# A change to a kernel

A Trainium2 kernel in Tile for eight cores. Each change is traced through the code before it is run; then its result is given, and at the end why.

## The inputs

From the reference program:

~~~python
kernel_name = 'mk_prb_d1_jaxref_r8_4c99b2'
~~~

The reference program's inputs, by name, type and shape, before any split over the cores:

~~~text
L0_attn_x: bfloat16 [8, 512, 128]
L0_attn_ln_w: bfloat16 [128]
L0_attn_ln_b: bfloat16 [128]
L0_attn_uv_w: bfloat16 [640, 128]
L0_attn_uv_b: bfloat16 [640]
L0_attn_gamma: bfloat16 [2, 128]
L0_attn_beta: bfloat16 [2, 128]
L0_attn_w: bfloat16 [127]
L0_attn_o_w: bfloat16 [128, 256]
L0_attn_o_b: bfloat16 [128]
L0_ffn_W_router: bfloat16 [128, 8]
L0_ffn_W_up: bfloat16 [8, 128, 512]
L0_ffn_W_down: bfloat16 [8, 512, 128]
L0_ffn_W_sh_up: bfloat16 [128, 512]
L0_ffn_W_sh_down: bfloat16 [512, 128]
~~~

## The kernel

This version passes the check below.

~~~python
import numpy as np
import ml_dtypes
import concourse.bass as bass
from concourse import mybir
BF = mybir.dt.bfloat16
F32 = mybir.dt.float32
ACT = mybir.ActivationFunctionType
ALU = mybir.AluOpType
ALL8 = ("core_a", "core_b", "hbm")
INV_FREQ = (
    "0000803fe5cf933fd5b0aa3f501cc53fa99ee33ff46c034096c4174044422f40c2624a4021b6694061f1864061d49b4000f3b340"
    "58cdcf4055f7ef40e68d0a4100002041dfc338410a5d5541646376412a438e413148a441bcb5bd41d612db4172fbfc41d5111242"
    "b9ad284279c94242c0ef604257e0814295fa95426031ad420000c842d6f4e642265a05431efe1943f4d331433e5a4d432b236d43"
    "c5eb8843271d9e434a96b64327d9d243d87bf343d8950c446d5822443b793b44b77d584400007a4406599044b0b0a644a67dc044"
    "f148de4467580045fb351445b7262b4571a44545dc3b6445b8c78345672d98454ebbaf4588eeca458957ea45934e0746"
)
def input_shard_spec():
    return {"L0_attn_x": (ALL8, None, None)}
def host_constants():
    inv = np.frombuffer(bytes.fromhex(INV_FREQ), dtype="<f4")
    pos = np.arange(512, dtype=np.float32)
    ang = (pos[:, None] * inv[None, :]).astype(np.float32).astype(np.float64)
    sin, cos = np.sin(ang).T, np.cos(ang).T
    c = np.concatenate([cos, cos], 0)
    s = np.concatenate([-sin, sin], 0)
    ident = np.eye(128)
    perm = np.roll(np.eye(128), 64, axis=1)
    return np.concatenate([ident, perm, c, s], 1).astype(ml_dtypes.bfloat16)
ENG = mybir.EngineType
def kernel(tc, ins, outs):
    nc = tc.nc
    x = ins["L0_attn_x"]
    out = outs[0]
    w_in = ins["L0_attn_w"]
    const = nc.inline_tensor(host_constants(), name="host_consts")
    rext = nc.dram_tensor("rext", [1024], BF)
    eps = 1e-5
    inv_s = float(1.0 / np.sqrt(128.0))
    with (
        tc.sbuf_pool(name="w", bufs=1) as wp,
        tc.sbuf_pool(name="a", bufs=1) as ap,
        tc.sbuf_pool(name="h", bufs=8) as hp,
        tc.psum_pool(name="pacc", bufs=1) as pacc,
    ):
        pools = {}
        def sb(shape, dt=BF, name=None, pool=ap):
            return pool.tile(shape, dt, name=name)
        def ps(shape, dt=F32, name=None):
            return pools["now"].tile(shape, dt, name=name, tag="w")
        with tc.manual_schedule(engines={ENG.PE, ENG.Activation, ENG.DVE, ENG.Pool, ENG.SP}):
            x_sb = sb([128, 4, 128], name="x_sb")
            nc.sync.dma_start(out=x_sb[:, 0:2, :].rearrange("p c d -> p (c d)"), in_=x[0, 0:256].rearrange("(p c) d -> p (c d)", c=2))
            nc.scalar.dma_start(out=x_sb[:, 2:4, :], in_=x[0, 256:512].rearrange("(c p) d -> p c d", c=2))
            wr = wp.tile([128, 8], BF, name="wr")
            nc.scalar.dma_start(out=wr[:], in_=ins["L0_ffn_W_router"][:, :])
            cols = wp.tile([128, 11], BF, name="cols")
            nc.scalar.dma_start(out=cols[:, 9:10], in_=ins["L0_attn_ln_w"][:].unsqueeze(1))
            nc.gpsimd.dma_start(out=cols[:, 10:11], in_=ins["L0_attn_ln_b"][:].unsqueeze(1))
            nc.scalar.preload_act_table(ACT.Silu)
            cst = wp.tile([128, 1280], BF, name="cst")
            nc.sync.dma_start(out=cst[:, 0:256], in_=const[:, 0:256])
            ident, perm = cst[:, 0:128], cst[:, 128:256]
            uvw = wp.tile([128, 5, 128], BF, name="uvw")
            nc.sync.dma_start(out=uvw[:], in_=ins["L0_attn_uv_w"][:, :].rearrange("(c p) h -> p c h", p=128))
            nc.sync.dma_start(out=cols[:, 0:5].unsqueeze(2), in_=bass.AP(ins["L0_attn_uv_b"], 0, [[1, 128], [128, 5], [1, 1]]), allow_slow_non_contiguous=True)
            nc.sync.dma_start(out=cols[:, 5:7].unsqueeze(2), in_=bass.AP(ins["L0_attn_gamma"], 0, [[1, 128], [128, 2], [1, 1]]), allow_slow_non_contiguous=True)
            nc.sync.dma_start(out=cols[:, 7:9].unsqueeze(2), in_=bass.AP(ins["L0_attn_beta"], 0, [[1, 128], [128, 2], [1, 1]]), allow_slow_non_contiguous=True)
            vb = wp.tile([1, 256], BF, name="vb")
            nc.sync.dma_start(out=vb[:], in_=ins["L0_attn_uv_b"][256:512].unsqueeze(0))
            nc.gpsimd.dma_start(out=rext[0:321].unsqueeze(1), in_=bass.AP(w_in, 0, [[0, 321], [1, 1]]))
            nc.sync.dma_start(out=bass.AP(rext, 321, [[127, 2], [1, 127]]), in_=bass.AP(w_in, 0, [[0, 2], [1, 127]]))
            nc.gpsimd.dma_start(out=rext[575:1024].unsqueeze(1), in_=bass.AP(w_in, 126, [[0, 449], [1, 1]]))
            ow = wp.tile([128, 256], BF, name="ow")
            nc.sync.dma_start(out=ow[:], in_=ins["L0_attn_o_w"][:, :])
            wup = wp.tile([128, 9, 512], BF, name="wup")
            wdn = wp.tile([128, 9, 4, 128], BF, name="wdn")
            nc.sync.dma_start(out=cst[:, 256:1280], in_=const[:, 256:1280])
            nc.sync.dma_start(out=wup[:, 8, :], in_=ins["L0_ffn_W_sh_up"][:, :])
            nc.sync.dma_start(out=wdn[:, 8], in_=ins["L0_ffn_W_sh_down"][:, :].rearrange("(p c) d -> p c d", c=4))
            toep = wp.tile([128, 896], BF, name="toep")
            nc.sync.dma_start(out=toep[:], in_=bass.AP(rext, 0, [[1, 128], [1, 896]]))
            ob = wp.tile([128, 128], BF, name="ob")
            nc.sync.dma_start(out=ob[:], in_=bass.AP(ins["L0_attn_o_b"], 0, [[0, 128], [1, 128]]))
            for g in range(2):
                es = slice(2 * g, 2 * g + 2)
                nc.sync.dma_start(out=wup[:, es, :], in_=ins["L0_ffn_W_up"][es, :, :].rearrange("e d h -> d e h"))
                nc.sync.dma_start(out=wdn[:, es], in_=ins["L0_ffn_W_down"][es, :, :].rearrange("e (p c) d -> p e c d", c=4))
            ones = wp.tile([128, 256], BF, name="ones")
            nc.vector.memset(ones[:], 1.0)
            nones = wp.tile([128, 128], BF, name="nones")
            nc.vector.memset(nones[:], -1.0 / 128.0)
            mhalf = wp.tile([128, 4], F32, name="mhalf")
            nc.vector.memset(mhalf[:], -0.5)
            phalf = wp.tile([128, 4, 2], F32, name="phalf")
            nc.vector.memset(phalf[:], 0.5)
            banks = [pacc.tile([128, 2, 256], F32, name=f"acc{h}") for h in range(2)]
            accs = [b[:].rearrange("p k n -> p (k n)")[:, 0:256].rearrange("p (k n) -> p k n", k=2) for b in banks]
            def warm(n):
                for _ in range(n):
                    nc.tensor.matmul(accs[1], lhsT=ones[:, 0:128], rhs=ones[:], start=True, stop=True)
            early = tc.psum_pool(name="pe", bufs=6)
            pools["now"] = early.__enter__()
            warm(11)
            pxT = ps([128, 4, 128], BF, "pxT")
            for k in range(4):
                nc.tensor.transpose(pxT[:, k, :], x_sb[:, k, :], ident)
            pcm = ps([128, 8], F32, "pcm")
            nc.tensor.matmul(pcm[:], lhsT=nones[:], rhs=wr[:], start=True, stop=True)
            warm(4)
            xT = sb([128, 4, 128], name="xT")
            nc.scalar.copy(xT[:], pxT[:])
            puvb = ps([128, 2, 128], BF, "puvb")
            puv = ps([128, 4, 128], BF, "puv")
            uvT = wp.tile([128, 6, 128], BF, name="uvT")
            st = sb([128, 4, 6], F32, "st")
            mv = sb([128, 4, 2], F32, "mv")
            rr = sb([128, 2, 4], F32, "rr")
            rst = sb([128, 2, 4], F32, "rst")
            vec = wp.tile([128, 2, 11], F32, name="vec")
            cm = sb([128, 2, 8], name="cm", pool=wp)
            def stats(k):
                nc.vector.bn_stats(out=st[:, k, :], in_=x_sb[:, k, :])
            def aggr(k):
                nc.vector.bn_aggr(out=mv[:, k, :], in_=st[:, k, :])
            def var2(h):
                hs = slice(2 * h, 2 * h + 2)
                nc.vector.tensor_scalar(out=rr[:, 1, hs], in0=mv[:, hs, 1], scalar1=1.0 + eps, scalar2=eps * eps, op0=ALU.mult, op1=ALU.add)
                nc.gpsimd.tensor_tensor(out=rst[:, 1, hs], in0=rr[:, 1, hs], in1=mhalf[:, hs], op=ALU.pow)
            stats(0)
            stats(1)
            aggr(0)
            aggr(1)
            var2(0)
            stats(2)
            stats(3)
            aggr(2)
            aggr(3)
            nc.vector.tensor_copy(cm[:, 0, :], pcm[:])
            var2(1)
            nc.vector.tensor_scalar(out=rr[:, 0, :], in0=mv[:, :, 1], scalar1=eps, scalar2=None, op0=ALU.add)
            nc.gpsimd.tensor_tensor(out=rst[:, 0, :], in0=rr[:, 0, :], in1=mhalf[:], op=ALU.pow)
            nc.vector.tensor_tensor(out=cm[:, 1, :], in0=pcm[:], in1=cm[:, 0, :], op=ALU.subtract)
            x2 = sb([128, 4, 128], name="x2")
            px2 = [ps([128, 2, 128], BF, f"px2{h}") for h in range(2)]
            x2T = sb([128, 512], name="x2T")
            pr = ps([128, 48], F32, "pr")
            def x2_part(k):
                nc.vector.tensor_scalar(out=x2[:, k, :], in0=x_sb[:, k, :], scalar1=mv[:, k, 0:1], scalar2=rst[:, 1, k : k + 1], op0=ALU.subtract, op1=ALU.mult)
                nc.tensor.transpose(px2[k // 2][:, k % 2, :], x2[:, k, :], ident)
            def x2T_half(h, eng):
                o = x2T[:, 0:256].rearrange("d (p c) -> d c p", c=2) if h == 0 else x2T[:, 256:512].rearrange("d (c p) -> d c p", c=2)
                i = px2[h][:]
                if eng is nc.scalar:
                    nc.scalar.activation(o, i, ACT.Identity, bias=vec[:, 0, 10:11], scale=vec[:, 0, 9:10])
                else:
                    nc.vector.tensor_scalar(out=o, in0=i, scalar1=vec[:, 0, 9:10], scalar2=vec[:, 0, 10:11], op0=ALU.mult, op1=ALU.add)
            nc.tensor.transpose(puvb[:, 0, :], uvw[:, 4, :], ident)
            nc.tensor.transpose(puvb[:, 1, :], uvw[:, 4, :], perm)
            nc.scalar.copy(uvT[:, 4:6, :], puvb[:])
            for k in range(4):
                for j, r in enumerate((wr[:], cm[:, 0, :], cm[:, 1, :])):
                    nc.tensor.matmul(pr[:, 8 * k : 8 * k + 8], lhsT=xT[:, k, :], rhs=r, start=j == 0, stop=j == 2)
            x2_part(0)
            x2_part(1)
            nc.vector.tensor_copy(vec[:, 0, 9:11], cols[:, 9:11])
            x2T_half(0, nc.scalar)
            for k in range(4):
                nc.tensor.transpose(puv[:, k, :], uvw[:, k, :], ident)
            nc.scalar.copy(uvT[:, 0:4, :], puv[:])
            x2_part(2)
            x2_part(3)
            top = sb([128, 4, 8], F32, "top")
            lg = sb([128, 4, 8], F32, "lg")
            tl = sb([128, 4, 2], F32, "tl")
            nmr = sb([128, 4], F32, "nmr")
            xn = sb([128, 4, 128], name="xn")
            nc.vector.tensor_copy(lg[:], pr[:, 0:32].rearrange("p (k e) -> p k e", k=4))
            nc.tensor.matmul(pr[:, 32:41], lhsT=perm, rhs=cols[:, 0:9], start=True, stop=True)
            warm(4)
            nc.vector.max(out=top[:, 0, :], in_=lg[:, 0, :])
            x2T_half(1, nc.vector)
            nc.vector.scalar_tensor_tensor(out=nmr[:], in0=mv[:, :, 0], scalar=-1.0, in1=rst[:, 0, :], op0=ALU.mult, op1=ALU.mult)
            for k in range(1, 4):
                nc.vector.max(out=top[:, k, :], in_=lg[:, k, :])
            nc.vector.tensor_copy(vec[:, 0, 0:9], cols[:, 0:9])
            nc.vector.tensor_tensor(out=tl[:], in0=top[:, :, 0:2], in1=rst[:, 0, :].unsqueeze(2).to_broadcast([128, 4, 2]), op=ALU.mult)
            def norm(k, eng):
                eng.tensor_scalar(out=xn[:, k, :], in0=x_sb[:, k, :], scalar1=rst[:, 0, k : k + 1], scalar2=nmr[:, k : k + 1], op0=ALU.mult, op1=ALU.add)
            norm(0, nc.gpsimd)
            norm(1, nc.gpsimd)
            nb = sb([128, 2, 512], name="nb")
            pba = [ps([128, 512], F32, "pba0")]
            pxn = ps([128, 4, 128], BF, "pxn")
            pba.append(ps([128, 512], F32, "pba1"))
            po = ps([128, 2, 128], BF, "po")
            for k in range(2):
                nc.tensor.matmul(pba[k][:], lhsT=uvT[:, 4 + k, :], rhs=x2T[:], start=True, stop=True)
            for k in range(2):
                nc.tensor.transpose(po[:, k, :], ow[:, bass.ts(k, 128)], ident)
            th = sb([128, 4, 2], F32, "th")
            nc.scalar.activation(th[:], tl[:], ACT.Tanh, scale=0.5)
            nc.vector.tensor_copy(vec[:, 1, 0:9], pr[:, 32:41])
            for k in range(2):
                nc.scalar.activation(nb[:, k, :], pba[k][:], ACT.Silu, bias=vec[:, k, 4:5])
            gb = sb([128, 2, 4], F32, "gb", wp)
            pb = sb([128, 4, 2], F32, "pb")
            psm = sb([128, 4], F32, "psm")
            pi = sb([128, 4], F32, "pi")
            cw = sb([128, 4, 2], F32, "cw")
            sq = sb([128, 4, 2], F32, "sq")
            m0 = sb([128, 4, 8], F32, "m0")
            m1 = sb([128, 4, 8], F32, "m1")
            sc = sb([128, 4, 8], name="sc")
            ra = [sb([128, 2, 512], name=f"rope{j}") for j in range(2)]
            qk = sb([128, 2, 512], name="qk")
            rope_t = cst[:, 256:1280].rearrange("p (k n) -> p k n", k=2)
            def rope_ts(j, k):
                nc.vector.tensor_scalar(out=ra[j][:, k, :], in0=nb[:, k, :], scalar1=gb[:, k, j : j + 1], scalar2=gb[:, k, 2 + j : 3 + j], op0=ALU.mult, op1=ALU.add)
            def rope_mul(j, eng):
                eng.tensor_tensor(out=ra[j][:], in0=ra[j][:], in1=rope_t, op=ALU.mult)
            def rope_add(j):
                nc.vector.tensor_tensor(out=qk[:, j, :], in0=ra[j][:, 0, :], in1=ra[j][:, 1, :], op=ALU.add)
            def masks(t):
                nc.vector.tensor_tensor(out=(m0, m1)[t][:], in0=lg[:], in1=top[:, :, t : t + 1].to_broadcast([128, 4, 8]), op=ALU.is_equal)
            def scales(h):
                ks = slice(2 * h, 2 * h + 2)
                for t, m in enumerate((m0, m1)):
                    nc.vector.tensor_tensor(out=m[:, ks, :], in0=m[:, ks, :], in1=sq[:, ks, t : t + 1].to_broadcast([128, 2, 8]), op=ALU.mult)
                nc.vector.tensor_tensor(out=sc[:, ks, :], in0=m0[:, ks, :], in1=m1[:, ks, :], op=ALU.add)
            norm(2, nc.vector)
            nc.vector.tensor_scalar(out=pb[:], in0=th[:], scalar1=0.5, scalar2=0.5, op0=ALU.mult, op1=ALU.add)
            norm(3, nc.vector)
            nc.vector.scalar_tensor_tensor(out=psm[:], in0=pb[:, :, 0], scalar=1e-6, in1=pb[:, :, 1], op0=ALU.add, op1=ALU.add)
            nc.vector.tensor_copy(gb[:], vec[:, :, 5:9])
            nc.vector.reciprocal(pi[:], psm[:])
            nc.vector.tensor_scalar(out=gb[:, :, 0:4:2], in0=vec[:, :, 5:9:2], scalar1=inv_s, scalar2=None, op0=ALU.mult)
            nc.vector.tensor_tensor(out=cw[:], in0=pb[:], in1=pi[:].unsqueeze(2).to_broadcast([128, 4, 2]), op=ALU.mult)
            for h in range(2):
                ks = slice(2 * h, 2 * h + 2)
                nc.gpsimd.tensor_tensor(out=sq[:, ks, :], in0=cw[:, ks, :], in1=phalf[:, ks, :], op=ALU.pow)
            for k in range(4):
                nc.tensor.transpose(pxn[:, k, :], xn[:, k, :], ident)
            xnT = sb([128, 512], name="xnT")
            nc.scalar.copy(xnT[:], pxn[:].rearrange("d k p -> d (k p)"))
            owT = wp.tile([128, 2, 128], BF, name="owT")
            nc.vector.tensor_copy(owT[:], po[:])
            rope_ts(0, 0)
            rope_ts(1, 0)
            masks(0)
            masks(1)
            scales(0)
            rope_ts(1, 1)
            rope_ts(0, 1)
            early.__exit__(None, None, None)
            late = tc.psum_pool(name="pl", bufs=3, reuse_waits="tile")
            pools["now"] = late.__enter__()
            v = sb([128, 4, 256], name="v")
            for g in range(2):
                nc.tensor.matmul(banks[g][:], lhsT=ones[0:1, 0:128], rhs=vb[:].unsqueeze(1).to_broadcast([1, 2, 256]), start=True, stop=False)
                for k in range(2):
                    nc.tensor.matmul(banks[g][:, k, :], lhsT=x2T[:, bass.ts(2 * g + k, 128)], rhs=uvT[:, 2:4, :], start=False, stop=k == 1)
                nc.scalar.activation(v[:, 2 * g : 2 * g + 2, :], banks[g][:], ACT.Silu)
            resid = sb([128, 4, 128], F32, "resid")
            uT = sb([128, 2, 512], name="uT")
            def project_u():
                p = ps([128, 2, 512], F32, "pu")
                for k in range(2):
                    nc.tensor.matmul(p[:, k, :], lhsT=uvT[:, k, :], rhs=x2T[:], start=True, stop=True)
                return p
            def act_u(p):
                for k in range(2):
                    nc.scalar.activation(uT[:, k, :], p[:, k, :], ACT.Silu, bias=vec[:, 0, k : k + 1])
            def down(acc, hh, e, cols=(0, 1), start=False, last=False):
                for cs in ((0, 1), (2, 3)):
                    for j, t in enumerate(cols):
                        for c in cs:
                            nc.tensor.matmul(acc[:, j, :], lhsT=hh[:, c, 128 * t : 128 * t + 128], rhs=wdn[:, e, c, :], start=start and j + c == 0, stop=last and j == len(cols) - 1 and c == 3)
            scT = sb([8, 512], name="scT")
            scb = sb([128, 8, 512], name="scb")
            xe = sb([128, 8, 512], name="xe")
            def scales_T(h, step):
                if step == 0:
                    for k in range(2):
                        nc.tensor.matmul(banks[0][0:8, h, bass.ts(k, 128)], lhsT=sc[:, 2 * h + k, :], rhs=ident, start=True, stop=True)
                else:
                    nc.scalar.copy(scT[:, 256 * h : 256 * h + 256], banks[0][0:8, h, :])
            def spread(h):
                for e in range(2):
                    nc.tensor.matmul(banks[1 - h][:, e, :], lhsT=ident[0:8, e : e + 1].to_broadcast([8, 128]), rhs=scT[:, 256 * h : 256 * h + 256], start=True, stop=True)
            def X01(h):
                cs = slice(256 * h, 256 * h + 256)
                for e in range(2):
                    nc.vector.tensor_tensor(out=xe[:, e, cs], in0=xnT[:, cs], in1=banks[1 - h][:, e, :], op=ALU.mult)
            kT = sb([128, 4, 512], name="kT")
            g_ = sb([128, 2, 512], name="g_")
            mines = [sb([128, 2, 128], name="mine0")] + [sb([128, 1, 128], name=f"mine{h}") for h in (1, 2)]
            residb = sb([128, 1, 128], F32, "residb")
            units = [(0, 0, 256), (1, 0, 256), (0, 256, 256), (1, 256, 256)] + [(e, 0, 256) for e in range(2, 8)]
            units += [(e, 256, 256) for e in range(2, 6)] + [(e, t, 128) for t in (256, 384) for e in (6, 7)]
            units += [(8, 0, 256), (8, 256, 256)]
            hhs = {}
            pas = []
            def U(i, later=False, act=True, dummies=0, parts=(slice(0, 4),)):
                e, t0, n = units[i]
                p = ps([128, 4, n], F32, "pup")
                r = hp.tile([128, 4, n], BF, name="r", tag="r")
                hh = hp.tile([128, 4, n], BF, name="hh", tag="hh")
                for _ in range(dummies):
                    nc.tensor.matmul(p[:, 0, :], lhsT=ones[:, 0:128], rhs=ones[:, 0:n], start=True, stop=True)
                for c in range(4):
                    nc.tensor.matmul(p[:, c, :], lhsT=wup[:, e, c:512:4], rhs=xe[:, e, t0 : t0 + n] if e < 8 else xnT[:, t0 : t0 + n], start=True, stop=True)
                hhs[i] = hh
                def square(eng=nc.vector, part=None):
                    for cs in parts if part is None else parts[part : part + 1]:
                        if eng is None:
                            nc.scalar.activation(r[:, cs, :], p[:, cs, :], ACT.Relu)
                        else:
                            eng.tensor_tensor(out=hh[:, cs, :], in0=r[:, cs, :], in1=r[:, cs, :], op=ALU.mult)
                if act:
                    square(None)
                if not later:
                    square()
                return square
            def D(i, acc=None, cols=None, **kw):
                e, t0, n = units[i]
                down(accs[t0 // 256] if acc is None else acc, hhs[i], e, range(n // 128) if cols is None else cols, **kw)
            pqs = []
            def PS(g):
                p = ps([128, 2, 512], F32, "pq")
                for k in range(2):
                    nc.tensor.matmul(p[:, k, :], lhsT=qk[:, 1, bass.ts(2 * g + k, 128)], rhs=qk[:, 0, :], start=True, stop=True)
                b = hp.tile([128, 2, 512], BF, name="bk", tag="r")
                for k in range(2):
                    c = 2 * g + k
                    nc.vector.tensor_tensor(out=b[:, k, :], in0=p[:, k, :], in1=toep[:, 128 * c : 128 * c + 512][:, ::-1], op=ALU.add)
                pqs.append(b)
            rks = {}
            def PK(g, eng, step):
                if step == 0:
                    rks[g] = hp.tile([128, 2, 512], BF, name="rk", tag="r")
                    nc.scalar.activation(rks[g][:], pqs[g][:], ACT.Relu)
                else:
                    eng.tensor_tensor(out=kT[:, 2 * g : 2 * g + 2, :], in0=rks[g][:], in1=rks[g][:], op=ALU.mult)
            def A(c, es=(0, 1)):
                if c == 0:
                    pas.append(ps([128, 2, 512], F32, "pa"))
                for e in es:
                    nc.tensor.matmul(pas[0][:, e, :], lhsT=v[:, c, bass.ts(e, 128)], rhs=kT[:, c, :], start=c == 0, stop=c == 3)
            as_ = sb([128, 2, 512], name="as_")
            def G(step):
                if step == 0:
                    nc.scalar.copy(as_[:], pas[0][:])
                else:
                    nc.vector.tensor_tensor(out=g_[:], in0=as_[:], in1=uT[:], op=ALU.mult)
            def O(h, acc, cols=(0, 1)):
                for j, t in enumerate(cols):
                    for e in range(2):
                        g = g_[:, e, t:256:2] if h == 0 else g_[:, e, 256 + 128 * t : 384 + 128 * t]
                        nc.tensor.matmul(acc[:, j, :], lhsT=g, rhs=owT[:, e, :], start=False, stop=False)
            def X(e):
                nc.gpsimd.tensor_tensor(out=xe[:, e, :], in0=xnT[:], in1=scb[:, e, :], op=ALU.mult)
            def add(o, a, b):
                nc.vector.tensor_tensor(out=o, in0=a, in1=b, op=ALU.add)
            rope_mul(1, nc.gpsimd)
            scales(1)
            sq18 = U(18, later=True, act=False)
            scales_T(0, 0)
            scales_T(0, 1)
            sq18(None)
            sq19 = U(19, later=True, act=False)
            spread(0)
            scales_T(1, 0)
            scales_T(1, 1)
            for e in range(2, 8):
                nc.sync.dma_start(out=scb[:, e, :], in_=scT[e : e + 1, :].unsqueeze(1).to_broadcast([1, 128, 512]))
            for g in range(2, 4):
                es = slice(2 * g, 2 * g + 2)
                nc.sync.dma_start(out=wup[:, es, :], in_=ins["L0_ffn_W_up"][es, :, :].rearrange("e d h -> d e h"))
                nc.sync.dma_start(out=wdn[:, es], in_=ins["L0_ffn_W_down"][es, :, :].rearrange("e (p c) d -> p e c d", c=4))
            sq19(None)
            X01(0)
            rope_mul(0, nc.vector)
            sq0 = U(0, later=True, dummies=4)
            spread(1)
            rope_add(0)
            rope_add(1)
            X01(1)
            sq18(nc.gpsimd)
            sq19(nc.gpsimd)
            for e in range(2, 8):
                X(e)
            for a, b in ((x_sb[:], xn[:]), (resid[:], ob[:].unsqueeze(1).to_broadcast([128, 4, 128]))):
                nc.gpsimd.tensor_tensor(out=resid[:], in0=a, in1=b, op=ALU.add)
            sq1 = U(1, later=True)
            PS(0)
            sq0()
            sq1()
            U(2)
            PK(0, nc.vector, 0)
            PK(0, nc.vector, 1)
            D(18, start=True)
            PS(1)
            U(3)
            act_u(project_u())
            PK(1, nc.vector, 0)
            PK(1, nc.vector, 1)
            D(0)
            D(1)
            D(19, start=True)
            A(0)
            A(1)
            D(2)
            U(4)
            D(3)
            U(5)
            A(2)
            A(3)
            G(0)
            G(1)
            D(4)
            U(6)
            D(5)
            U(7)
            for i in range(8, 13):
                square = U(i, later=True)
                if i == 8:
                    O(0, accs[0])
                    O(1, accs[1], (0,))
                D(i - 2, last=i - 2 == 9)
                if i == 11:
                    add(mines[0][:], accs[0], resid[:, 0:2, :])
                square()
            U(13)
            D(11)
            U(14)
            U(15)
            D(12)
            U(16)
            D(13, accs[1], (0,))
            square = U(17, later=True, parts=(slice(0, 2), slice(2, 4)))
            D(14, accs[1])
            D(15, accs[1], last=True)
            add(mines[1][:], accs[1][:, 0:1, :], resid[:, 2:3, :])
            square(part=0)
            square(part=1)
            add(residb[:], accs[1][:, 1:2, :], resid[:, 3:4, :])
            D(13, accs[0], (1,), start=True)
            O(1, accs[0], (1,))
            D(16, accs[0])
            D(17, accs[0], last=True)
            add(mines[2][:], accs[0][:, 0:1, :], residb[:])
            late.__exit__(None, None, None)
        spans = (
            (0, 256, mines[0][:], nc.sync),
            (256, 384, mines[1][:], nc.sync),
            (384, 448, mines[2][0:64], nc.scalar),
            (448, 512, mines[2][64:128], nc.sync),
        )
        got = [ap.tile([128, (b - a) // 16 * 128], BF, name=f"got{a}") for a, b, _, _ in spans]
        with tc.collective(replica_groups=[list(range(8))], shared_outs=[g[:] for g in got], sems=len(spans)) as cc:
            for j, (_, _, src, _) in enumerate(spans):
                cc.remote_dma_broadcast_einops(got[j][:], src.rearrange("p c d -> p (c d)"), remote_sem=cc.sems[j], repeat="R (q c) f -> S (R q) (c f)", sizes={"q": 16})
            for j in range(len(spans)):
                cc.wait_inc(cc.sems[j], 16, acquire=[got[j][:]])
        for j, (a, b, _, queue) in enumerate(spans):
            queue.dma_start(out=out[:, a:b, :].rearrange("r (q c) d -> r q (c d)", q=16), in_=got[j][:])
~~~

## The check

Each version is built for the chip and then run in the instruction-level simulator with its race detector on. The run must end, and the outputs must be finite and agree with the reference within bounds. A version can fail by a data race, a semaphore race, a deadlock, NaN or inf, wrong values, a read of memory that it has not written, or a refusal by the build. The simulator fills memory that was never written with NaN and refuses most reads of bytes that still belong to an earlier tile. Tile gives a tile its slot at its first write; tiles of one tag take their slots in the order in which the code first writes them, while other ready work may be reordered; a deadlock over slots is found when the kernel is built.

## Change 1, to the kernel above

~~~diff
--- before.py
+++ after.py
@@ -1,3 +1,4 @@
+import re
 import numpy as np
 import ml_dtypes
 import concourse.bass as bass
@@ -77,14 +78,20 @@
             nc.sync.dma_start(out=cst[:, 256:1280], in_=const[:, 256:1280])
             nc.sync.dma_start(out=wup[:, 8, :], in_=ins["L0_ffn_W_sh_up"][:, :])
             nc.sync.dma_start(out=wdn[:, 8], in_=ins["L0_ffn_W_sh_down"][:, :].rearrange("(p c) d -> p c d", c=4))
+            def load_up(g):
+                es = slice(2 * g, 2 * g + 2)
+                nc.sync.dma_start(out=wup[:, es, :], in_=ins["L0_ffn_W_up"][es, :, :].rearrange("e d h -> d e h"))
+            def load_down(g):
+                es = slice(2 * g, 2 * g + 2)
+                nc.sync.dma_start(out=wdn[:, es], in_=ins["L0_ffn_W_down"][es, :, :].rearrange("e (p c) d -> p e c d", c=4))
+            load_up(0)
             toep = wp.tile([128, 896], BF, name="toep")
             nc.sync.dma_start(out=toep[:], in_=bass.AP(rext, 0, [[1, 128], [1, 896]]))
             ob = wp.tile([128, 128], BF, name="ob")
             nc.sync.dma_start(out=ob[:], in_=bass.AP(ins["L0_attn_o_b"], 0, [[0, 128], [1, 128]]))
-            for g in range(2):
-                es = slice(2 * g, 2 * g + 2)
-                nc.sync.dma_start(out=wup[:, es, :], in_=ins["L0_ffn_W_up"][es, :, :].rearrange("e d h -> d e h"))
-                nc.sync.dma_start(out=wdn[:, es], in_=ins["L0_ffn_W_down"][es, :, :].rearrange("e (p c) d -> p e c d", c=4))
+            load_down(0)
+            load_up(1)
+            load_down(1)
             ones = wp.tile([128, 256], BF, name="ones")
             nc.vector.memset(ones[:], 1.0)
             nones = wp.tile([128, 128], BF, name="nones")
@@ -176,7 +183,8 @@
             xn = sb([128, 4, 128], name="xn")
             nc.vector.tensor_copy(lg[:], pr[:, 0:32].rearrange("p (k e) -> p k e", k=4))
             nc.tensor.matmul(pr[:, 32:41], lhsT=perm, rhs=cols[:, 0:9], start=True, stop=True)
-            warm(4)
+            for g in range(2):
+                nc.tensor.matmul(banks[g][:], lhsT=ones[0:1, 0:128], rhs=vb[:].unsqueeze(1).to_broadcast([1, 2, 256]), start=True, stop=False)
             nc.vector.max(out=top[:, 0, :], in_=lg[:, 0, :])
             x2T_half(1, nc.vector)
             nc.vector.scalar_tensor_tensor(out=nmr[:], in0=mv[:, :, 0], scalar=-1.0, in1=rst[:, 0, :], op0=ALU.mult, op1=ALU.mult)
@@ -252,203 +260,155 @@
             rope_ts(1, 1)
             rope_ts(0, 1)
             early.__exit__(None, None, None)
-            late = tc.psum_pool(name="pl", bufs=3, reuse_waits="tile")
+            late = tc.psum_pool(name="pl", bufs=1, reuse_waits="tile")
             pools["now"] = late.__enter__()
             v = sb([128, 4, 256], name="v")
             for g in range(2):
-                nc.tensor.matmul(banks[g][:], lhsT=ones[0:1, 0:128], rhs=vb[:].unsqueeze(1).to_broadcast([1, 2, 256]), start=True, stop=False)
                 for k in range(2):
                     nc.tensor.matmul(banks[g][:, k, :], lhsT=x2T[:, bass.ts(2 * g + k, 128)], rhs=uvT[:, 2:4, :], start=False, stop=k == 1)
-                nc.scalar.activation(v[:, 2 * g : 2 * g + 2, :], banks[g][:], ACT.Silu)
             resid = sb([128, 4, 128], F32, "resid")
             uT = sb([128, 2, 512], name="uT")
-            def project_u():
-                p = ps([128, 2, 512], F32, "pu")
-                for k in range(2):
-                    nc.tensor.matmul(p[:, k, :], lhsT=uvT[:, k, :], rhs=x2T[:], start=True, stop=True)
-                return p
-            def act_u(p):
-                for k in range(2):
-                    nc.scalar.activation(uT[:, k, :], p[:, k, :], ACT.Silu, bias=vec[:, 0, k : k + 1])
-            def down(acc, hh, e, cols=(0, 1), start=False, last=False):
-                for cs in ((0, 1), (2, 3)):
-                    for j, t in enumerate(cols):
-                        for c in cs:
-                            nc.tensor.matmul(acc[:, j, :], lhsT=hh[:, c, 128 * t : 128 * t + 128], rhs=wdn[:, e, c, :], start=start and j + c == 0, stop=last and j == len(cols) - 1 and c == 3)
             scT = sb([8, 512], name="scT")
             scb = sb([128, 8, 512], name="scb")
             xe = sb([128, 8, 512], name="xe")
-            def scales_T(h, step):
-                if step == 0:
-                    for k in range(2):
-                        nc.tensor.matmul(banks[0][0:8, h, bass.ts(k, 128)], lhsT=sc[:, 2 * h + k, :], rhs=ident, start=True, stop=True)
-                else:
-                    nc.scalar.copy(scT[:, 256 * h : 256 * h + 256], banks[0][0:8, h, :])
-            def spread(h):
-                for e in range(2):
-                    nc.tensor.matmul(banks[1 - h][:, e, :], lhsT=ident[0:8, e : e + 1].to_broadcast([8, 128]), rhs=scT[:, 256 * h : 256 * h + 256], start=True, stop=True)
-            def X01(h):
-                cs = slice(256 * h, 256 * h + 256)
-                for e in range(2):
-                    nc.vector.tensor_tensor(out=xe[:, e, cs], in0=xnT[:, cs], in1=banks[1 - h][:, e, :], op=ALU.mult)
             kT = sb([128, 4, 512], name="kT")
+            as_ = sb([128, 2, 512], name="as_")
             g_ = sb([128, 2, 512], name="g_")
             mines = [sb([128, 2, 128], name="mine0")] + [sb([128, 1, 128], name=f"mine{h}") for h in (1, 2)]
             residb = sb([128, 1, 128], F32, "residb")
             units = [(0, 0, 256), (1, 0, 256), (0, 256, 256), (1, 256, 256)] + [(e, 0, 256) for e in range(2, 8)]
             units += [(e, 256, 256) for e in range(2, 6)] + [(e, t, 128) for t in (256, 384) for e in (6, 7)]
             units += [(8, 0, 256), (8, 256, 256)]
-            hhs = {}
-            pas = []
-            def U(i, later=False, act=True, dummies=0, parts=(slice(0, 4),)):
-                e, t0, n = units[i]
-                p = ps([128, 4, n], F32, "pup")
-                r = hp.tile([128, 4, n], BF, name="r", tag="r")
-                hh = hp.tile([128, 4, n], BF, name="hh", tag="hh")
-                for _ in range(dummies):
-                    nc.tensor.matmul(p[:, 0, :], lhsT=ones[:, 0:128], rhs=ones[:, 0:n], start=True, stop=True)
-                for c in range(4):
-                    nc.tensor.matmul(p[:, c, :], lhsT=wup[:, e, c:512:4], rhs=xe[:, e, t0 : t0 + n] if e < 8 else xnT[:, t0 : t0 + n], start=True, stop=True)
-                hhs[i] = hh
-                def square(eng=nc.vector, part=None):
-                    for cs in parts if part is None else parts[part : part + 1]:
-                        if eng is None:
-                            nc.scalar.activation(r[:, cs, :], p[:, cs, :], ACT.Relu)
-                        else:
-                            eng.tensor_tensor(out=hh[:, cs, :], in0=r[:, cs, :], in1=r[:, cs, :], op=ALU.mult)
-                if act:
-                    square(None)
-                if not later:
-                    square()
-                return square
-            def D(i, acc=None, cols=None, **kw):
-                e, t0, n = units[i]
-                down(accs[t0 // 256] if acc is None else acc, hhs[i], e, range(n // 128) if cols is None else cols, **kw)
-            pqs = []
-            def PS(g):
-                p = ps([128, 2, 512], F32, "pq")
-                for k in range(2):
-                    nc.tensor.matmul(p[:, k, :], lhsT=qk[:, 1, bass.ts(2 * g + k, 128)], rhs=qk[:, 0, :], start=True, stop=True)
-                b = hp.tile([128, 2, 512], BF, name="bk", tag="r")
-                for k in range(2):
-                    c = 2 * g + k
-                    nc.vector.tensor_tensor(out=b[:, k, :], in0=p[:, k, :], in1=toep[:, 128 * c : 128 * c + 512][:, ::-1], op=ALU.add)
-                pqs.append(b)
-            rks = {}
-            def PK(g, eng, step):
-                if step == 0:
-                    rks[g] = hp.tile([128, 2, 512], BF, name="rk", tag="r")
-                    nc.scalar.activation(rks[g][:], pqs[g][:], ACT.Relu)
-                else:
-                    eng.tensor_tensor(out=kT[:, 2 * g : 2 * g + 2, :], in0=rks[g][:], in1=rks[g][:], op=ALU.mult)
-            def A(c, es=(0, 1)):
-                if c == 0:
-                    pas.append(ps([128, 2, 512], F32, "pa"))
-                for e in es:
-                    nc.tensor.matmul(pas[0][:, e, :], lhsT=v[:, c, bass.ts(e, 128)], rhs=kT[:, c, :], start=c == 0, stop=c == 3)
-            as_ = sb([128, 2, 512], name="as_")
-            def G(step):
-                if step == 0:
-                    nc.scalar.copy(as_[:], pas[0][:])
-                else:
-                    nc.vector.tensor_tensor(out=g_[:], in0=as_[:], in1=uT[:], op=ALU.mult)
-            def O(h, acc, cols=(0, 1)):
+            p, r, hh = {}, {}, {}
+            mul, relu = ALU.mult, ACT.Relu
+            def psum(name, shape, slot):
+                p[name] = pools["now"].tile(shape, F32, name=f"p{name}", tag=f"w{slot}")
+                return p[name]
+            def down(acc, i, cols=None, start=False, last=False):
+                cols = range(units[i][2] // 128) if cols is None else cols
+                for cs in ((0, 1), (2, 3)):
+                    for j, t in enumerate(cols):
+                        for c in cs:
+                            nc.tensor.matmul(acc[:, j, :], lhsT=hh[i][:, c, 128 * t : 128 * t + 128], rhs=wdn[:, units[i][0], c, :], start=start and j + c == 0, stop=last and j == len(cols) - 1 and c == 3)
+            def out_proj(acc, h, cols, last=False):
                 for j, t in enumerate(cols):
                     for e in range(2):
                         g = g_[:, e, t:256:2] if h == 0 else g_[:, e, 256 + 128 * t : 384 + 128 * t]
-                        nc.tensor.matmul(acc[:, j, :], lhsT=g, rhs=owT[:, e, :], start=False, stop=False)
-            def X(e):
-                nc.gpsimd.tensor_tensor(out=xe[:, e, :], in0=xnT[:], in1=scb[:, e, :], op=ALU.mult)
-            def add(o, a, b):
-                nc.vector.tensor_tensor(out=o, in0=a, in1=b, op=ALU.add)
-            rope_mul(1, nc.gpsimd)
-            scales(1)
-            sq18 = U(18, later=True, act=False)
-            scales_T(0, 0)
-            scales_T(0, 1)
-            sq18(None)
-            sq19 = U(19, later=True, act=False)
-            spread(0)
-            scales_T(1, 0)
-            scales_T(1, 1)
-            for e in range(2, 8):
-                nc.sync.dma_start(out=scb[:, e, :], in_=scT[e : e + 1, :].unsqueeze(1).to_broadcast([1, 128, 512]))
-            for g in range(2, 4):
-                es = slice(2 * g, 2 * g + 2)
-                nc.sync.dma_start(out=wup[:, es, :], in_=ins["L0_ffn_W_up"][es, :, :].rearrange("e d h -> d e h"))
-                nc.sync.dma_start(out=wdn[:, es], in_=ins["L0_ffn_W_down"][es, :, :].rearrange("e (p c) d -> p e c d", c=4))
-            sq19(None)
-            X01(0)
-            rope_mul(0, nc.vector)
-            sq0 = U(0, later=True, dummies=4)
-            spread(1)
-            rope_add(0)
-            rope_add(1)
-            X01(1)
-            sq18(nc.gpsimd)
-            sq19(nc.gpsimd)
-            for e in range(2, 8):
-                X(e)
-            for a, b in ((x_sb[:], xn[:]), (resid[:], ob[:].unsqueeze(1).to_broadcast([128, 4, 128]))):
+                        nc.tensor.matmul(acc[:, j, :], lhsT=g, rhs=owT[:, e, :], start=False, stop=last and j == len(cols) - 1 and e == 1)
+            def op_T(i, eng, slot, last):
+                for k in range(2):
+                    nc.tensor.matmul(banks[0][0:8, i, bass.ts(k, 128)], lhsT=sc[:, 2 * i + k, :], rhs=ident, start=True, stop=True)
+            copied = []
+            def op_C(i, eng, slot, last):
+                o, src = scT[:, 256 * i : 256 * i + 256], banks[0][0:8, i, :]
+                if eng is nc.scalar:
+                    nc.scalar.copy(o, src)
+                else:
+                    nc.vector.tensor_copy(o, src)
+                copied.append(i)
+                if len(copied) == 2:
+                    for e in range(8):
+                        nc.sync.dma_start(out=scb[:, e, :], in_=scT[e : e + 1, :].unsqueeze(1).to_broadcast([1, 128, 512]))
+                    for g in (2, 3):
+                        load_up(g)
+                        load_down(g)
+            def op_V(i, eng, slot, last):
+                nc.scalar.activation(v[:, 2 * i : 2 * i + 2, :], banks[i][:], ACT.Silu)
+            def op_X(e, eng, slot, last):
+                eng.tensor_tensor(out=xe[:, e, :], in0=xnT[:], in1=scb[:, e, :], op=mul)
+            def op_U(i, eng, slot, last):
+                e, t0, n = units[i]
+                src = xe[:, e, t0 : t0 + n] if 2 <= e < 8 else xnT[:, t0 : t0 + n]
+                psum(i, [128, 4, n], slot)
+                for c in range(4):
+                    nc.tensor.matmul(p[i][:, c, :], lhsT=wup[:, e, c:512:4], rhs=src, start=True, stop=True)
+            def op_r(i, eng, slot, last):
+                e, _, n = units[i]
+                r[i] = sb([128, 4, n], name=f"r{i}")
+                if eng is nc.vector:
+                    eng.tensor_scalar(out=r[i][:], in0=p[i][:], scalar1=0.0, scalar2=None, op0=ALU.max)
+                    return
+                for cs in (slice(0, 2), slice(2, 4)) if i == 17 else (slice(0, 4),):
+                    nc.scalar.activation(r[i][:, cs, :], p[i][:, cs, :], relu)
+            def op_t(i, eng, slot, last):
+                e, t0, n = units[i]
+                eng.tensor_tensor(out=r[i][:], in0=r[i][:], in1=scb[:, e, t0 : t0 + n].unsqueeze(1).to_broadcast([128, 4, n]), op=mul)
+            def op_h(i, eng, slot, last):
+                hh[i] = sb([128, 4, units[i][2]], name=f"hh{i}")
+                for cs in (slice(0, 2), slice(2, 4)) if i == 17 else (slice(0, 4),):
+                    eng.tensor_tensor(out=hh[i][:, cs, :], in0=r[i][:, cs, :], in1=r[i][:, cs, :], op=mul)
+            def op_D(i, eng, slot, last):
+                if i == 13 and slot == "a":
+                    down(accs[1], 13, (0,))
+                elif i == 13:
+                    down(accs[0], 13, (1,), start=True)
+                elif i in (16, 17):
+                    down(accs[0], i, last=last)
+                else:
+                    down(accs[units[i][1] // 256], i, start=i in (18, 19), last=last)
+            def op_rope(j, eng, slot, last):
+                eng.tensor_tensor(out=ra[j][:], in0=ra[j][:], in1=rope_t, op=mul)
+            def op_qk(j, eng, slot, last):
+                nc.vector.tensor_tensor(out=qk[:, j, :], in0=ra[j][:, 0, :], in1=ra[j][:, 1, :], op=ALU.add)
+            def op_PU(_, eng, slot, last):
+                psum("u", [128, 2, 512], slot)
+                for k in range(2):
+                    nc.tensor.matmul(p["u"][:, k, :], lhsT=uvT[:, k, :], rhs=x2T[:], start=True, stop=True)
+            def op_au(_, eng, slot, last):
+                for k in range(2):
+                    nc.scalar.activation(uT[:, k, :], p["u"][:, k, :], ACT.Silu, bias=vec[:, 0, k : k + 1])
+            bk = [sb([128, 2, 512], name=f"bk{g}") for g in range(2)]
+            rk = [sb([128, 2, 512], name=f"rk{g}") for g in range(2)]
+            def op_PS(g, eng, slot, last):
+                psum(f"s{g}", [128, 2, 512], slot)
+                for k in range(2):
+                    nc.tensor.matmul(p[f"s{g}"][:, k, :], lhsT=qk[:, 1, bass.ts(2 * g + k, 128)], rhs=qk[:, 0, :], start=True, stop=True)
+            def op_bk(g, eng, slot, last):
+                for k in range(2):
+                    c = 2 * g + k
+                    nc.vector.tensor_tensor(out=bk[g][:, k, :], in0=p[f"s{g}"][:, k, :], in1=toep[:, 128 * c : 128 * c + 512][:, ::-1], op=ALU.add)
+            def op_rk(g, eng, slot, last):
+                nc.scalar.activation(rk[g][:], bk[g][:], relu)
+            def op_kT(g, eng, slot, last):
+                eng.tensor_tensor(out=kT[:, 2 * g : 2 * g + 2, :], in0=rk[g][:], in1=rk[g][:], op=mul)
+            def op_A(c, eng, slot, last):
+                if c == 0:
+                    psum("a", [128, 2, 512], slot)
+                for e in range(2):
+                    nc.tensor.matmul(p["a"][:, e, :], lhsT=v[:, c, bass.ts(e, 128)], rhs=kT[:, c, :], start=c == 0, stop=c == 3)
+            def op_G(i, eng, slot, last):
+                if i == 0:
+                    nc.scalar.copy(as_[:], p["a"][:])
+                else:
+                    nc.vector.tensor_tensor(out=g_[:], in0=as_[:], in1=uT[:], op=mul)
+            def op_O(i, eng, slot, last):
+                if i == 0:
+                    out_proj(accs[0], 0, (0, 1), last)
+                elif slot == "a":
+                    out_proj(accs[1], 1, (0,))
+                else:
+                    out_proj(accs[0], 1, (1,), last)
+            def op_res(i, eng, slot, last):
+                a, b = ((x_sb[:], xn[:]), (resid[:], ob[:].unsqueeze(1).to_broadcast([128, 4, 128])))[i]
                 nc.gpsimd.tensor_tensor(out=resid[:], in0=a, in1=b, op=ALU.add)
-            sq1 = U(1, later=True)
-            PS(0)
-            sq0()
-            sq1()
-            U(2)
-            PK(0, nc.vector, 0)
-            PK(0, nc.vector, 1)
-            D(18, start=True)
-            PS(1)
-            U(3)
-            act_u(project_u())
-            PK(1, nc.vector, 0)
-            PK(1, nc.vector, 1)
-            D(0)
-            D(1)
-            D(19, start=True)
-            A(0)
-            A(1)
-            D(2)
-            U(4)
-            D(3)
-            U(5)
-            A(2)
-            A(3)
-            G(0)
-            G(1)
-            D(4)
-            U(6)
-            D(5)
-            U(7)
-            for i in range(8, 13):
-                square = U(i, later=True)
-                if i == 8:
-                    O(0, accs[0])
-                    O(1, accs[1], (0,))
-                D(i - 2, last=i - 2 == 9)
-                if i == 11:
-                    add(mines[0][:], accs[0], resid[:, 0:2, :])
-                square()
-            U(13)
-            D(11)
-            U(14)
-            U(15)
-            D(12)
-            U(16)
-            D(13, accs[1], (0,))
-            square = U(17, later=True, parts=(slice(0, 2), slice(2, 4)))
-            D(14, accs[1])
-            D(15, accs[1], last=True)
-            add(mines[1][:], accs[1][:, 0:1, :], resid[:, 2:3, :])
-            square(part=0)
-            square(part=1)
-            add(residb[:], accs[1][:, 1:2, :], resid[:, 3:4, :])
-            D(13, accs[0], (1,), start=True)
-            O(1, accs[0], (1,))
-            D(16, accs[0])
-            D(17, accs[0], last=True)
-            add(mines[2][:], accs[0][:, 0:1, :], residb[:])
+            def op_mine(i, eng, slot, last):
+                a, b = ((accs[0], resid[:, 0:2, :]), (accs[1][:, 0:1, :], resid[:, 2:3, :]), (accs[0][:, 0:1, :], residb[:]))[i]
+                nc.vector.tensor_tensor(out=mines[i][:], in0=a, in1=b, op=ALU.add)
+            def op_residb(_, eng, slot, last):
+                nc.vector.tensor_tensor(out=residb[:], in0=accs[1][:, 1:2, :], in1=resid[:, 3:4, :], op=ALU.add)
+            plan = """
+            V1/a U19/p0 rope0/g V0/a r19/a rope1/v U0/p1 T0/p U18/p2 T1/p C0/a qk1/v r18/v h18/v PU/p0 C1/a r0/a au/a U1/p1 U3/p2
+            qk0/v r1/a U2/p0 r3/a D18/p h19/g t0/v h0/v PS0/p1 t1/g D19/p X2/v r2/a U10/p2 bk0/v U4/p0 D0/p X4/g X3/v h1/v U5/p1
+            r10/a PS1/p2 r4/a r5/a X6/g D1/p X5/v X7/v rk0/a h4/v U7/p0 r7/a t3/g D4/p bk1/v U6/p1 U9/p2 h5/v r6/a D5/p U11/p0
+            kT0/v h7/v A0/p1 D7/p rk1/a r9/v res0/g A1/p kT1/v U8/p2 h6/v A2/p t2/v r11/a U13/p0 h10/g r8/a h9/v h8/v A3/p U16/p2
+            G0/a h11/g D6/p D8/p U14/p1 G1/v r13/a r14/a D9/p res1/g r16/a O0/p! U12/p0 r12/a U15/p1 U17/p2 mine0/v h2/g h14/v
+            O1a/p h3/v h13/v D11/p D3/p r17/a r15/a h16/g h17/v D14/p D2/p h15/g h12/v D10/p D12/p D13a/p D15/p! mine1/v residb/v
+            D13b/p O1b/p D16/p D17/p! mine2/v
+            """
+            kinds = {f[3:]: fn for f, fn in locals().items() if f.startswith("op_")}
+            engines = {"p": nc.tensor, "a": nc.scalar, "v": nc.vector, "g": nc.gpsimd}
+            for kind, index, part, eng, slot, end in re.findall(r"(T|C|V|X|U|rope|res(?=\d)|residb|r|t|h|D|qk|PU|au|PS|bk|kT|A|G|O|rk|mine)(\d*)([ab]?)/([pavg])(\d?)(!?)", plan):
+                kinds[kind](int(index or 0), engines[eng], part or slot, bool(end))
             late.__exit__(None, None, None)
         spans = (
             (0, 256, mines[0][:], nc.sync),
~~~

### Trace

1. The hunks in order.
 - `import re`: used only by the parser of `plan`.
 - Loads: `load_up` and `load_down` wrap the `wup`/`wdn` DMAs on `nc.sync`; `load_up(0)` moves ahead of `toep`, the others stay after `ob`.
 - `warm(4)` after the `pr[:, 32:41]` matmul gives way to the two `vb` bias matmuls into `banks[0]` and `banks[1]`; the later bias matmuls go.
 - `late` goes from `bufs=3`, tag `w`, to `bufs=1`, tags `w0`, `w1`, `w2`.
 - The whole issue section is replaced. It held the helpers and the calls from `rope_mul(1, nc.gpsimd)`, `scales(1)`, onward. `op_*` functions driven by `plan` replace it. New tiles are `r{i}`, `hh{i}`, `bk{g}`, `rk{g}`. `scb` is filled for e = 0..7, and experts 0 and 1 take `xnT` and are scaled after the relu by `op_t`.

2. Loads. `load_up(0)` writes `wup[:, 0:2]`, `load_down(0)` writes `wdn[:, 0:2]`; g = 1 covers experts 2 and 3; `op_C` issues g = 2 and 3. Entry 8 is loaded before. All nine entries are written ahead of their `op_U` or `op_D`. This place closes.

3. Bias moved early. Does anything clear or overwrite the banks between it and `op_V`? The `warm(11)` and first `warm(4)` write `accs[1]` earlier. After the bias, the next bank writes are `nc.tensor.matmul(banks[g][:, k, :], ..., start=False, stop=k == 1)`. The `early` tiles live in other banks. The Trainium skill says that a matmul without `first_mm` adds where the written-bit is set; the bias covers all 512 columns, so each half adds. `vb` is loaded and `ones` is set earlier. Closed.

4. PSUM total. `[128, 4, 256]` F32 and `[128, 2, 512]` F32 are each 4096 bytes per partition, two banks. Three tags with one buffer take six banks, and `pacc` takes two: eight. That fits, since `early` is closed first.

5. SBUF. In `units`, sixteen entries have n = 256 (2 KiB) and four have n = 128 (1 KiB), so `r` takes 36 KiB and `hh` 36 KiB. `bk` and `rk` add 8 KiB. The remaining tiles are about 27 KiB in `wp`, about 45 KiB in `ap` and 8 KiB for `got`: near 160 KiB, far from 208. `hp` is no longer used.

6. Parsing. Does the pattern lose a token? `rk0/a`: `r` is tried first, `k` is neither digit nor slash, so it backtracks to `rk`. `residb/v`: `res(?=\d)` fails and `residb` matches. `D13a/p` gives part `a`, so `slot` is `a`. `PU/p0` and `kT0/v` match whole. `O0/p!` sets `end`. `locals()` is evaluated in the kernel's scope and finds every `op_` name. Each token maps to a function; none of the kinds computes `sc`.

7. Slots. Is any tile read after the next tile of its tag is first written?
 - w0: U19, r19; PU, au; U2, r2; U4, r4; U7, r7; U11, r11; U13, r13; U12, r12.
 - w1: U0, r0; U1, r1; PS0, bk0; U5, r5; U6, r6; A0..A3, G0; U14, r14; U15, r15.
 - w2: U18, r18; U3, r3; U10, r10; PS1, bk1; U9, r9; U8, r8; U16, r16; U17, r17.
 In each chain the reader stands before the next writer in the plan, for example `r1/a` before `PS0/p1` and `G0/a` before `U14/p1`. No cycle over slots is found.

8. Operands of `op_U`. U10 and U4 are expert 2, after `X2/v`. U5 is expert 3, after `X3/v`. U7 (expert 5) is after `X5/v`; U6 (expert 4) after `X4/g`; U9 (expert 7) after `X7/v`; U8 (expert 6) after `X6/g`. Experts 0, 1 and 8 read `xnT`, which is written earlier. The four units of experts 0 and 1 have t0, t1, t2, t3 before their h. Because the scale is a square root of a gate and not negative, scaling after relu gives the same product.

9. Accumulators. D18 starts `accs[0]` after V0, T0, T1, C0 and C1; D0, D1, D4, D5, D7, D6, D8, D9 and O0 follow, then `mine0`. That is all of token half 0. D19 starts `accs[1]` after V1; O1a, D11, D3, D14, D2, D10, D12, D13a, D15 follow, then `mine1` and `residb`. D13b starts `accs[0]` anew after `mine0`, then O1b, D16, D17. Every h precedes its D. Attention also holds: qk1 and qk0 before PS0, rk0 and kT0 before A0, kT1 before A2, and au and G0 before G1.

10. Engine legality. `r18/v` and `r9/v` read PSUM on VectorE with one tensor input, and the GpSimd tokens (`rope0`, `X4`, `X6`, `t1`, `t3`, `h` and `res`) use SBUF operands only. The Trainium skill forbids GpSimd on PSUM, and none of these touches it. Closed.

11. Sources of the gate scales. Who writes `sc` before `op_T`? The only writer is in `scales(h)`: `nc.vector.tensor_tensor(out=sc[:, ks, :], ...)` with `ks = slice(2 * h, 2 * h + 2)`. The kept lines before `early.__exit__` are `masks(0)`, `masks(1)`, `scales(0)`, `rope_ts(1, 1)`, `rope_ts(0, 1)`. That writes `sc[:, 0:2, :]`. The call `scales(1)` stood only in the removed block, after `rope_mul(1, nc.gpsimd)`.

12. Could it be kept elsewhere? The hunk headers `-176,7 +183,8` and `-252,203 +260,155` both leave a shift of +8 at the start of the last hunk, so no line is inserted between them. The added text defines no replacement and never names `scales`. Thus `sc[:, 2:4, :]` is never written.

13. First reader. `T0/p` reads `lhsT=sc[:, 2 * i + k, :]` for rows 0 and 1, which are written. `T1/p` reads rows 2 and 3: two `[128, 8]` bf16 blocks with no producer. `sc` is a single-buffer tile of its own name, so nothing else fills it. The simulator's fill there is NaN. If the read were let through, the NaN would pass through `banks[0][0:8, 1, :]`, `C1/a`, `scT[:, 256:512]` and `scb`, then into every routed expert of tokens 256 to 511.

14. Weighing. The build-side suspicions (slots, space, operands) close in steps 4 to 10, and the orders traced there hold. The certain fault on every schedule is the read of `sc[:, 2:4, :]` in `op_T(1)`, left without a writer by dropping `scales(1)`. The forecast is a failure as a read of never-written memory; its downstream sign would be NaN, the second candidate.

Verdict before the run: it reads memory that it has not written, or goes out of bounds (chance of passing: 3 in 100).

### Result

The version read memory that it had not written, or went out of bounds.

~~~text
concourse.bass_interp.WorkerFailure: Worker process crashed during simulation: 1 (exit code 1), 2 (exit code 1), 3 (exit code 1), 4 (exit code 1), 5 (exit code 1), 6 (exit code 1), 7 (exit code 1), 8 (exit code 1)
Worker 1 raised RuntimeError: Attempt to read data for sbuf tensor sc_282 (id: 46) accessed memory that's uninitialized
(The other workers' errors are in this exception's `raised`, and on stderr.)
~~~

## Trying a fix

Steps 11 to 13 already found this fault. The message's "sbuf tensor sc_282" is the tile `sc`, "uninitialized" in worker 1: `T1/p` reads its rows 2 and 3, whose writer `scales(1)` was dropped. The repair must supply that call after both masks and before `T1/p`.

~~~diff
--- before.py
+++ after.py
@@ -260,4 +260,5 @@
             rope_ts(1, 1)
             rope_ts(0, 1)
+            scales(1)
             early.__exit__(None, None, None)
             late = tc.psum_pool(name="pl", bufs=1, reuse_waits="tile")
~~~

`scales(1)` writes `sc[:, 2:4, :]` from masks and `sq` rows that are already produced, so `T1/p`, `C1/a` and the `scb` copies read defined data. It adds three VectorE instructions, no tile and no slot, and waits on no other engine than Pool, for earlier work. The remaining risk is a value or race fault in the plan that the first stop hid; a recount found every unit with its U, r, h and D in order, so a pass is likely. Chance of passing: 90 in 100.

The patched version passed the check.

The run confirms that `sc[:, 2:4, :]` gets its values before `op_T(1)` and that the first stop hid no second fault that this check finds; the patched version was not run on a chip. The patch cures the fault, since `scales(1)` computes the missing rows. It keeps the whole of the change; the call precedes `rope1/v` on VectorE. By the code it could equally stand just before `plan`.

## Why change 1 failed

The rule comes from the message: the bytes that a plain matmul such as `T1/p` reads must be written before they are read. Before the change the call `scales(1)` stood ahead of both `scales_T` pairs, so all four rows of `sc` had a writer. By the code a chip would be harmed too (not run): tokens 256 to 511 would get gate scales from whatever SBUF held, through `scT` and `scb`.

The trace in hindsight. Steps 11 to 13 decided it, and they hold.

Step 5 counts slightly low in "The remaining tiles are about 27 KiB in `wp`": `wup` and `wdn` alone are 9 × 512 × 2 = 9216 bytes each, and with `cst`, `toep`, `uvw`, `uvT`, `ow`, `owT`, `ones` and the small tiles `wp` holds about 28 KiB. Its "about 45 KiB in `ap`" is false: apart from `r`, `hh`, `bk`, `rk` and `got`, the tiles of `ap` add up to about 47 KiB, with `scb` and `xe` at 8 KiB each. The sum is then about 163 KiB, so the conclusion on space stands.

The pass of the patched version settles for the simulator and the build the doubts on slots, space, bank order and parsing in steps 3 to 10. The NaN route in step 13 was not reached, since the read itself was refused.

To carry over. When a block of direct calls is replaced by a table of operations, list every call in the removed block and find its counterpart, or the reason why it needs none, above all a helper called once per half with one call kept outside the block.
